# A change to a kernel

A Trainium2 kernel in raw Bass. Each change is traced through the code before it is run; then its result is given, and at the end why.

## The inputs

From the reference program:

~~~python
kernel_name = 'mk_xattn_seq_d2_seqx_r4_e4fad8'
~~~

The reference program's inputs, by name, type and shape:

~~~text
x: float32 [4, 512, 320]
ctx_2048: float32 [4, 512, 512]
fside_S_0: float32 [512]
L0_xattn_Wq: float32 [320, 320]
L0_xattn_Wk: float32 [320, 512]
L0_xattn_Wv: float32 [320, 512]
L0_xattn_Wk_ip: float32 [320, 512]
L0_xattn_Wv_ip: float32 [320, 512]
L0_xattn_Wo: float32 [320, 320]
L0_xattn_bo: float32 [320]
L1_xattn_W_q: float32 [320, 320]
L1_xattn_W_k: float32 [512, 320]
L1_xattn_W_v: float32 [512, 320]
L1_xattn_W_k_ip: float32 [512, 320]
L1_xattn_W_v_ip: float32 [512, 320]
L1_xattn_W_out: float32 [320, 320]
L1_xattn_b_out: float32 [320]
~~~

## The kernel

This version passes the check below. Parts that the changes do not touch are left out, as marked.

~~~python
from contextlib import ExitStack
import concourse.bass as bass
from concourse import mybir
ACT = mybir.ActivationFunctionType
ALU = mybir.AluOpType
AX = mybir.AxisListType
F32 = mybir.dt.float32
F32R = mybir.dt.float32r
P = 128
BATCH, S, C, E, T = 4, 512, 320, 512, 512
HEADS, D = 20, 16
PAIRS = HEADS // 2
TEXT0 = 77
IPN = 4
TEXT1 = T - IPN
SCALE = float(D) ** -0.5
SEM_SCALE = 0.5
EPS = 1e-12
SC = S // P
TB = T // P
EB = E // P
CB = [P, P, C - 2 * P]
CBN = len(CB)
PART = D
SCORE_ROWS = 3 * PART
SHIFT_ROW = 64
SHIFT_ROWS = 33
ALL_ROWS = SHIFT_ROW + SHIFT_ROWS
SLOT_LOADS = 6 * 16
V0W = 2 * (D + 1)
GA = T - P
GW = GA + D
GN = TEXT1 - P
# ... lines 34 to 58 stand in the diff
def build(nc, xT, ctxT, mask, wq0, wk0, wv0, wki0, wvi0, wo0, bo0, wq1, wk1, wv1, wki1, wvi1, wo1, bo1, outT):
    with ExitStack() as ctx:
        def sb(name, shape, dt=F32):
            return ctx.enter_context(nc.sbuf_tensor(name, shape, dt))
        def sem(name):
            return ctx.enter_context(nc.semaphore(name))
        scratch = {n: nc.dram_tensor(f"parts_{n}", [2, HEADS, D, S], F32, kind="Internal").ap()
                   for n in ("k0", "q0", "k1", "q1")}
        w_small = {n: sb(f"w_{n}", [P, CBN, C]) for n in ("q0", "o0", "q1", "o1")}
        w_big = {n: sb(f"w_{n}", [P, EB, C]) for n in ("k0", "v0", "ki0", "vi0", "k1", "v1", "ki1", "vi1")}
        bias_o = [sb(f"bias_o{l}", [P, CBN]) for l in range(2)]
        mask_sb = sb("mask_sb", [P, SC])
        ctx_sb = sb("ctx_sb", [P, EB, T])
        x_sb = sb("x_sb", [P, CBN, S])
        x1_sb = sb("x1_sb", [P, CBN, S])
        ident = sb("ident", [P, P])
        ident_r = sb("ident_r", [P, P], F32R)
        ones = sb("ones", [P, P])
        pick = sb("pick", [IPN, IPN, P])
        ip_rows = sb("ip_rows", [P, 1])
        v0_sb = sb("v0_sb", [P, TB, HEADS, V0W])
        v1_sb = sb("v1_sb", [P, TB, C])
# ... lines 81 to 86 stand in the diff
        k_slot = [[sb(f"k_slot{l}{p}", [ALL_ROWS, T], F32R) for p in range(2)] for l in range(2)]
        row_max = [[sb(f"row_max{l}{p}", [P, SC, SHIFT_ROWS], F32R) for p in range(2)] for l in range(2)]
        probsT = [sb(f"probsT{p}", [P, TB, S]) for p in range(2)]
        probs = [sb(f"probs{p}", [P, SC, S]) for p in range(2)]
        parts_q = sb("parts_q", [P, 2, CBN, S])
# ... lines 92 to 94 left out
        out_all = sb("out_all", [P, HEADS * SC * V0W])
        o0_all = out_all[:, :].rearrange("p (h c w) -> p h c w", h=HEADS, c=SC)
        o1_all = out_all[:, 0:HEADS * SC * OUT1].rearrange("p (h c w) -> p h c w", h=HEADS, c=SC)
        sz_all = sb("sz_all", [P, HEADS, SC, SZW])
# ... lines 99 to 104 stand in the diff
        ip_norm2 = sb("ip_norm2", [P, IPN])
        rip = sb("rip", [P, IPN])
        fused = sb("fused", [P, nd, IPN])
# ... lines 108 to 117 stand in the diff
        ps_b = ctx.enter_context(nc.psum_tensor("ps_b", [P, 512], F32))
        ps_m = ctx.enter_context(nc.psum_tensor("ps_m", [P, 512], F32))
        ring = [ps_s[:, 0, :], ps_s[:, 1, :], ps_t[:, 0, :], ps_t[:, 1, :]]
        weights_in = sem("weights_in")
        filled, built = sem("filled"), sem("built")
        ident_r_in = sem("ident_r_in")
        dve_consts_in = sem("dve_consts_in")
        ctx_in, x_in = sem("ctx_in"), sem("x_in")
        job_done = sem("job_done")
        freed = {"A": sem("freed_by_act"), "D": sem("freed_by_dve")}
        high_in = sem("high_in")
        ip_sq_in = sem("ip_sq_in")
        gram_copied = sem("gram_copied")
        stored = {n: sem(f"stored_{n}") for n in scratch}
        y_out = sem("y_out")
        passed = sem("passed")
        heads_ready = sem("heads_ready")
        chain = sem("chain")
        ask_root, root_in = sem("ask_root"), sem("root_in")
        ask_exp, exp_in = sem("ask_exp"), sem("exp_in")
        slots_in = [[sem(f"slots_in{l}{p}") for p in range(2)] for l in range(2)]
        s_half = [sem(f"s_half{l}") for l in range(2)]
        max_half = [sem(f"max_half{l}") for l in range(2)]
        maxT_done = [sem(f"maxT_done{l}") for l in range(2)]
# ... lines 142 to 147 stand in the diff
        p_chunk = sem("p_chunk")
        v_in = sem("v_in")
# ... lines 150 to 165 stand in the diff
            with eng.Fori(0, PAIRS - 1) as pair:
                step(b, 2 * pair, 0, True, True, True)
# ... lines 168 to 176 stand in the diff
            for n, src in (("q0", wq0), ("o0", wo0), ("q1", wq1), ("o1", wo1)):
                sp.dma_start(w_small[n][:, 0:2, :], src[0:2 * P, :].rearrange("(k p) n -> p k n", p=P)).then_inc(weights_in, 16)
                sp.dma_start(w_small[n][0:CB[2], 2, :], src[2 * P:C, :]).then_inc(weights_in, 16)
            for l, src in ((0, bo0), (1, bo1)):
                for m in range(CBN):
                    sp.dma_start(bias_o[l][0:CB[m], m:m + 1], src[m * P:m * P + CB[m], :]).then_inc(weights_in, 16)
            sp.dma_start(mask_sb[:, :], mask).then_inc(weights_in, 16)
            def store(b, name):
                for part in range(2):
                    dst = scratch[name][part, :, :, :].rearrange("h d s -> (h d) s")
                    sp.dma_start(dst[0:2 * P, :].rearrange("(k p) s -> p k s", p=P),
                                 parts[name][part][:, 0:2, :]).then_inc(stored[name], 16)
                    sp.dma_start(dst[2 * P:C, :], parts[name][part][0:CB[2], 2, :]).then_inc(stored[name], 16)
            def load_slots(b, l, n, par):
                qs, ks = scratch[f"q{l}"], scratch[f"k{l}"]
                sp.wait_ge(pt_half[l], 2 * (HEADS * b + n - 1) + CREDIT)
                for i, (qp, kp) in enumerate(((0, 0), (0, 1), (1, 0))):
                    rows = slice(PART * i, PART * i + PART)
                    sp.dma_start(q_slot[par][rows, :].bitcast(F32), qs[qp, n, :, :]).then_inc(slots_in[l][par], 16)
                    sp.dma_start(k_slot[l][par][rows, :].bitcast(F32), ks[kp, n, :, :]).then_inc(slots_in[l][par], 16)
            def load_all(b, l):
# ... lines 198 to 220 stand in the diff
            nc.gpsimd.memset(pick[:, :, :], 0.0).then_inc(filled, 1)
            nc.gpsimd.memset(ones[:, :], 1.0).then_inc(filled, 1)
            nc.gpsimd.memset(out_all[:, 0:1], 0.0).then_inc(out_moved, CREDIT)
            pool.wait_ge(filled, 3)
            nc.gpsimd.affine_select(out=ident[:, :], in_=ident[:, :], compare_op=ALU.not_equal, fill=1.0, base=0,
# ... lines 226 to 232 stand in the diff
                        pool.wait_ge(max_half[1], 2 * (g + 2) + half + 1 + CREDIT)
                        pool.sem_inc(passed, 1)
                        nc.gpsimd.tensor_scalar_mul(exp_bias[par][:, 2 * half:2 * half + 2],
                                                    row_max[1][par][:, 2 * half:2 * half + 2, 0].bitcast(F32), -SCALE)\
                            .then_inc(bias_in, 1)
                if use:
                    pool.wait_ge(z_done, SC * (g + 1) + CREDIT)
                    pool.sem_inc(passed, 1)
                    nc.gpsimd.tensor_copy(o1_all[:, n, :, 0:OUT1 - 2], head_out[par][:, :, 0:OUT1 - 2]).then_inc(out_moved, 1)
                if scores:
                    nc.gpsimd.tensor_copy(gram[par][:, :, GA:GW], v1_sb[:, :, :].rearrange("p t (h d) -> p t h d", d=D)[:, :, n + 2, :])\
                        .then_inc(v_in, 1)
# ... lines 245 to 251 stand in the diff
                    lo = P * max(i, 1) - P
                    last = nc.gpsimd.tensor_copy(gram[1][:, i, lo:GA], gram[0][:, i, lo:GA])
# ... lines 254 to 265 stand in the diff
                wait_job(act, b, name, m)
                nc.scalar.activation(parts[name][0][0:CB[m], m, :].bitcast(F32R), bank(name, m)[0:CB[m], :],
                                     ACT.Copy).then_inc(high_in, 1)
            def shift(b, l, n, par):
# ... lines 270 to 294 stand in the diff
                            act.wait_ge(bias_in, 2 * (g + 2) + c // 2 + 1)
                        act.wait_ge(z_done, SC * g + c + 1 + CREDIT) if use else None
# ... lines 297 to 346 stand in the diff
            nc.vector.memset(v0_sb[:, :, :, :], 0.0)
            nc.vector.memset(ip_rows[:, :], 1.0)
            nc.vector.memset(dump[:, 8:9], 0.0).then_inc(chain, 1)
# ... lines 350 to 358 left out
            nc.vector.memset(v0_sb[0:TEXT0, 0, :, 2 * D + 1:V0W], 0.0).then_inc(dve_consts_in, 1)
# ... lines 360 to 362 left out
            def link(b, ins):
                links[0] += 1
                ins.then_inc(chain, 1)
# ... lines 366 to 373 stand in the diff
                if scores:
                    for half in range(2):
                        cs = slice(2 * half, 2 * half + 2)
                        dve.wait_ge(s_half[0], 2 * (HEADS * b + n + 2) + half + 1)
# ... lines 378 to 383 stand in the diff
                    cs = slice(2 * half, 2 * half + 2)
                    if half == 0:
                        dve.wait_ge(sz_moved, g + 1) if use else None
                    dve.wait_ge(s_half[1], 2 * (g + 2) + half + 1)
                    nc.vector.tensor_copy(sz[par][:, cs, 0:IPN], ps_s[:, :, TEXT1:T])
                    nc.vector.tensor_reduce(out=row_max[1][par][:, cs, 0:1], in_=ps_s[:, :, 0:TEXT1], axis=AX.X,
                                            op=ALU.max).then_inc(max_half[1], 1)
# ... lines 391 to 399 left out
                for c in range(SC):
                    last = nc.vector.tensor_tensor_reduce(out=probs[par][:, c, 0:P], in0=ps_b[:, P * c:P * c + P], in1=probs[par][:, c, 0:P],
                                                          scale=1.0, scalar=0.0, op0=ALU.mult, op1=ALU.add,
                                                          accum_out=out[:, c, NB:NB + 1])
                last.then_inc(zb_done, 1)
                for c in range(SC):
                    dve.wait_ge(w_done, SC * g + c + 1)
                    nc.vector.tensor_copy(out[:, c, 0:IPN + D], ps_w[c % 2][:, GN:GW])
                    nc.vector.tensor_tensor_reduce(out=probs[par][:, c, P:TEXT1], in0=ps_w[c % 2][:, 0:GN], in1=probs[par][:, c, P:TEXT1],
                                                   scale=1.0, scalar=0.0, op0=ALU.mult, op1=ALU.add,
# ... lines 410 to 434 stand in the diff
                zr = stat[:, :, 0:2]
                link(b, nc.vector.reciprocal(zr, o0.rearrange("p n (a w) -> p n a w", a=2)[:, :, :, D]))
                nc.vector.tensor_tensor(wide[0], o0[:, :, 0:D], stat[:, :, 0:1].to_broadcast([P, nd, D]), ALU.mult)
                link(b, nc.vector.tensor_tensor(wide[1], o0[:, :, D + 1:2 * D + 1], stat[:, :, 1:2].to_broadcast([P, nd, D]), ALU.mult))
# ... lines 439 to 451 stand in the diff
                o1 = out_all[:, 0:nd * OUT1].rearrange("p (n w) -> p n w", w=OUT1)
                szf = sz_all[:, :, :, :].rearrange("p h c w -> p (h c) w")
                rz, n2, rn = stat[:, :, 2:3], stat[:, :, 3:4], stat[:, :, 4:5]
# ... lines 455 to 484 left out
                for i in range(IPN):
                    for c in range(SC):
                        last = nc.vector.tensor_tensor(w4[1][:, :, c, :], f4[:, :, c, i:i + 1].to_broadcast([P, HEADS, D]),
                                                       vr[:, i, :, :], ALU.mult)
# ... lines 489 to 503 stand in the diff
            pe.wait_ge(ident_r_in, 1)
            pe.wait_ge(dve_consts_in, 1)
            pe.wait_ge(weights_in, WEIGHTS)
            def mm(out, lhsT, rhs, start, stop):
# ... lines 508 to 517 stand in the diff
                for e in range(EB):
                    last = mm(out, lhs(e), rhs(e), e == 0, e == EB - 1)
                return last
            def over_c(out, w, m, src):
                for e in range(CBN):
                    last = mm(out, w[0:CB[e], e, m * P:m * P + CB[m]], src[0:CB[e], e, :], e == 0, e == CBN - 1)
                return last
            def head_scores(b, l, n, pair, par, half):
                g = HEADS * b + n
                if half == 0:
                    pe.wait_ge(slots_in[l][par], SLOT_LOADS * (PAIRS * b + pair + 2))
                if l == 0:
                    pe.wait_ge(max_half[0], 2 * (g + 2) + half + CREDIT)
                else:
                    pe.wait_ge(p_chunk, SC * (g + 2) + 2 * half + CREDIT)
                for i in range(2):
                    c = 2 * half + i
                    last = mm(ps_s[:, i, :], q_slot[par][0:SCORE_ROWS, P * c:P * c + P], k_slot[l][par][0:SCORE_ROWS, :], True, True)
                last.then_inc(s_half[l], 1)
# ... lines 537 to 541 left out
            def head_scoresT(b, l, n, par, half):
# ... lines 543 to 545 left out
                pe.wait_ge(pt_half[l], 2 * (g + 1) + half + CREDIT)
                for i in range(2):
                    t = 2 * half + i
                    last = mm(ps_t[:, i, :], k_slot[l][1 - par][:, P * t:P * t + P], q_slot[1 - par][:, :], True, True)
# ... lines 550 to 579 stand in the diff
                    pe.wait_ge(z_done, SC * g + c - 1 + CREDIT)
                    out = ps_w[c % 2]
                    for t in range(TB):
                        rows = P if t < TB - 1 else P - IPN
                        lo = P * max(t, 1) - P
                        last = mm(out[:, lo:GW], probsT[par][0:rows, t, P * c:P * c + P], gram[par][0:rows, t, lo:GW],
# ... lines 586 to 611 left out
            def run_pe_heads(step, b):
                step(b, -2, 0, False, False, True, -1)
                step(b, -1, 1, False, True, True, -1)
                with pe.Fori(0, PAIRS - 1) as pair:
                    step(b, 2 * pair, 0, True, True, True, pair)
# ... lines 617 to 651 stand in the diff
                    .then_inc(job_done, 1)
                wait_freed(pe, b, "vip", 0)
# ... lines 654 to 683 stand in the diff
    import numpy as np
    import concourse.bacc as bacc
    from concourse.bass_utils import run_bass_kernel_spmd
# ... lines 687 to 711 left out
    out = nc.dram_tensor("outT", [BATCH, C, S], F32, kind="ExternalOutput").ap()
# ... lines 713 to 715 left out
~~~

## The check

Each version is built for the chip and then run in the instruction-level simulator with its race detector on. The run must end, and the outputs must be finite and agree with the reference within bounds. A version can fail by a data race, a semaphore race, a deadlock, NaN or inf, wrong values, a read of memory that it has not written, or a refusal by the build. The simulator fills memory that was never written with NaN and refuses most reads of bytes that still belong to an earlier tile. The race detector takes semaphore waits and drains, with what follows from them, as order. Queue order serves between TensorE's matmuls and transposes, except in the row-tile case below; on another engine it does not order a compute instruction's write after an earlier compute instruction's read, whatever the distance. It also counts as data races, when nothing orders them, two engines on one PSUM bank and 32-partition quadrant, reads included; two matmuls from different row tiles of one tiling mode into one bank and quadrant; and two Pool instructions in which different Q7 cores both read or both write the same 16 partitions, the cores being counted from each operand's start partition. A wait on an engine's compute instruction covers its earlier compute instructions. Most reads of SBUF or PSUM bytes last written under another tensor's name are refused, padding included.

## Change 1, to the kernel above

~~~diff
--- before.py
+++ after.py
@@ -34,25 +34,32 @@
 OUT1 = 24
 A1, V1, NA, NB = 0, IPN, IPN + D, IPN + D + 1
 SZW = 8
+NEXT = (
+    [("v0t", 0, "A")]
+    + [("v0i", t, "A") for t in range(TB)]
+    + [("k0", m, "D") for m in range(CBN)]
+    + [("q0", m, "D") for m in range(CBN)]
+)
 JOBS = (
-    [("k0", m, "D") for m in range(CBN)]
-    + [("q0", m, "D") for m in range(CBN)]
-    + [("k1", m, "D") for m in range(CBN)]
-    + [("v0t", 0, "A")]
-    + [("v0i", t, "A") for t in range(TB)]
+    [("k1", m, "D") for m in range(CBN)]
     + [("g", i, "A") for i in range(TB)]
-    + [("v1", t, "D") for t in range(TB)]
-    + [("ipn", 0, "D"), ("vip", 0, "D")]
-    + [("vrep", n, "D") for n in range(IPN)]
     + [("tr0", m, "A") for m in range(CBN)]
     + [("x1", m, "D") for m in range(CBN)]
     + [("q1", m, "D") for m in range(CBN)]
+    + [("v1", t, "A") for t in range(TB)]
+    + [("ipn", 0, "D"), ("vip", 0, "D")]
+    + [("vrep", n, "D") for n in range(IPN)]
+    + NEXT
     + [("tr1", m, "A") for m in range(CBN)]
     + [("y", m, "D") for m in range(CBN)]
 )
 JOB = {(name, m): k for k, (name, m, _) in enumerate(JOBS)}
+FIRST_NEXT = JOB["v0t", 0]
 FREED_BY = [e for _, _, e in JOBS]
+BEFORE = {e: [x for _, _, x in NEXT].count(e) for e in "AD"}
 PER_B = {e: FREED_BY.count(e) for e in "AD"}
+HIGHS = ("k1", "q1", "k0", "q0")
+FIRST = "first"
 RING = 4
 WEIGHTS = 16 * (8 + 8 + 2 * CBN + 1)
 CREDIT = 8
@@ -81,6 +88,7 @@
         gram00 = sb("gram00", [P, P])
         gram = [sb(f"gram{p}", [P, TB, GW]) for p in range(2)]
         ip_sq = sb("ip_sq", [P, EB, IPN])
+        v0_slot = [sb(f"v0_slot{p}", [P, TB, V0W]) for p in range(2)]
         vip = sb("vip", [IPN, C])
         vip_rep = sb("vip_rep", [P, IPN, C])
         q_slot = [sb(f"q_slot{p}", [ALL_ROWS, S], F32R) for p in range(2)]
@@ -99,6 +107,7 @@
         dump = sb("dump", [P, 64])
         heads_out = sb("heads_out", [P, SC, C])
         heads_outT = sb("heads_outT", [P, CBN, S])
+        outT0 = [heads_outT[0:V0W, p, :] for p in range(2)]
         nd = HEADS * SC
         stat = sb("stat", [P, nd, 8])
         root = sb("root", [P, nd + IPN])
@@ -108,10 +117,9 @@
         wide = [probs[i][:, :, :].rearrange("p c s -> p (c s)")[:, 0:nd * D].rearrange("p (n d) -> p n d", d=D)
                 for i in range(2)]
         parts = {"k0": [probsT[0][:, 0:CBN, :], probsT[1][:, 0:CBN, :]],
-                 "k1": [probs[0][:, 0:CBN, :], probs[1][:, 0:CBN, :]],
+                 "k1": [probsT[0][:, 0:CBN, :], probsT[1][:, 0:CBN, :]],
                  "q0": [parts_q[:, 0, :, :], parts_q[:, 1, :, :]],
                  "q1": [parts_q[:, 0, :, :], parts_q[:, 1, :, :]]}
-        y_sb = parts_q[:, 1, :, :]
         ps_s = ctx.enter_context(nc.psum_tensor("ps_s", [P, 2, 512], F32))
         ps_t = ctx.enter_context(nc.psum_tensor("ps_t", [P, 2, 512], F32))
         ps_w = [ctx.enter_context(nc.psum_tensor(f"ps_w{i}", [P, 512], F32)) for i in range(2)]
@@ -142,6 +150,9 @@
         shift_in = [sem(f"shift_in{l}") for l in range(2)]
         st_half = [sem(f"st_half{l}") for l in range(2)]
         pt_half = [sem(f"pt_half{l}") for l in range(2)]
+        v0_in = sem("v0_in")
+        oT_done = sem("oT_done")
+        oT_moved = sem("oT_moved")
         o_done = sem("o_done")
         o_moved = sem("o_moved")
         bias_in = sem("bias_in")
@@ -150,16 +161,24 @@
         b_done, w_done = sem("b_done"), sem("w_done")
         zb_done, z_done = sem("zb_done"), sem("z_done")
         sz_moved, out_moved = sem("sz_moved"), sem("out_moved")
-        def jobs_before(engine, k):
-            return sum(1 for e in FREED_BY[:k] if e == engine)
+        def jobs_done(b, k):
+            return k - FIRST_NEXT if b is FIRST else len(JOBS) * b + len(NEXT) + k
+        def freed_value(b, e, k):
+            if b is FIRST:
+                return CREDIT + FREED_BY[FIRST_NEXT:k].count(e)
+            return PER_B[e] * b + BEFORE[e] + CREDIT + FREED_BY[:k].count(e)
         def wait_freed(eng, b, name, m):
             k = JOB[name, m]
             e = FREED_BY[k]
-            eng.wait_ge(freed[e], PER_B[e] * b + CREDIT + jobs_before(e, k) + 1)
+            eng.wait_ge(freed[e], freed_value(b, e, k + 1))
         def wait_job(eng, b, name, m):
-            eng.wait_ge(job_done, len(JOBS) * b + JOB[name, m] + 1)
+            eng.wait_ge(job_done, jobs_done(b, JOB[name, m] + 1))
         def bank(name, m):
             return ring[JOB[name, m] % RING]
+        def run_batches(eng, batch):
+            with eng.Fori(0, BATCH - 1) as b:
+                batch(b, True)
+            batch(BATCH - 1, False)
         def run_heads(eng, step, b):
             step(b, -2, 0, False, False, True)
             step(b, -1, 1, False, True, True)
@@ -168,9 +187,14 @@
                 step(b, 2 * pair + 1, 1, True, True, True)
             step(b, HEADS - 2, 0, True, True, False)
             step(b, HEADS - 1, 1, True, False, False)
+        def load_inputs(eng, batch):
+            eng.dma_start(ctx_sb[:, :, :], ctxT[batch, :, :].rearrange("(k p) t -> p k t", p=P)).then_inc(ctx_in, 16)
+            eng.dma_start(x_sb[:, 0:2, :], xT[batch, 0:2 * P, :].rearrange("(k p) s -> p k s", p=P)).then_inc(x_in, 16)
+            eng.dma_start(x_sb[0:CB[2], 2, :], xT[batch, 2 * P:C, :]).then_inc(x_in, 16)
         block = ctx.enter_context(nc.Block())
         @block.sync
         def _(sp):
+            load_inputs(sp, 0)
             for n, src in (("k0", wk0), ("ki0", wki0), ("v0", wv0), ("vi0", wvi0),
                            ("k1", wk1), ("ki1", wki1), ("v1", wv1), ("vi1", wvi1)):
                 sp.dma_start(w_big[n][:, :, :], src.rearrange("(k p) n -> p k n", p=P)).then_inc(weights_in, 16)
@@ -198,23 +222,19 @@
                 with sp.Fori(0, PAIRS) as pair:
                     load_slots(b, l, 2 * pair, 0)
                     load_slots(b, l, 2 * pair + 1, 1)
-            with sp.Fori(0, BATCH) as b:
-                sp.wait_ge(freed["D"], PER_B["D"] * b + CREDIT)
-                sp.dma_start(ctx_sb[:, :, :], ctxT[b, :, :].rearrange("(k p) t -> p k t", p=P)).then_inc(ctx_in, 16)
-                sp.dma_start(x_sb[:, 0:2, :], xT[b, 0:2 * P, :].rearrange("(k p) s -> p k s", p=P)).then_inc(x_in, 16)
-                sp.dma_start(x_sb[0:CB[2], 2, :], xT[b, 2 * P:C, :]).then_inc(x_in, 16)
-                for name in ("k0", "q0", "k1"):
+            def split_and_loaded(b, batch, l, names):
+                for name in names:
                     wait_freed(sp, b, name, CBN - 1)
                     store(b, name)
-                for name in ("k0", "q0", "k1"):
-                    sp.wait_ge(stored[name], 64 * (b + 1))
+                for name in names:
+                    sp.wait_ge(stored[name], 64 * (batch + 1))
                 sp.sem_inc(passed, 1)
-                load_all(b, 0)
-                wait_freed(sp, b, "q1", CBN - 1)
-                store(b, "q1")
-                sp.wait_ge(stored["q1"], 64 * (b + 1))
-                sp.sem_inc(passed, 1)
-                load_all(b, 1)
+                load_all(batch, l)
+            split_and_loaded(FIRST, 0, 0, ("k0", "q0"))
+            with sp.Fori(0, BATCH - 1) as b:
+                split_and_loaded(b, b, 1, ("k1", "q1"))
+                split_and_loaded(b, b + 1, 0, ("k0", "q0"))
+            split_and_loaded(BATCH - 1, BATCH - 1, 1, ("k1", "q1"))
         @block.gpsimd
         def _(pool):
             nc.gpsimd.memset(ident[:, :], 0.0).then_inc(filled, 1)
@@ -226,7 +246,12 @@
                                     pattern=[[-1, P]], channel_multiplier=1).then_inc(built, 1)
             nc.gpsimd.affine_select(out=pick[:, :, :], in_=pick[:, :, :], compare_op=ALU.not_equal, fill=1.0, base=0,
                                     pattern=[[-1, IPN], [0, P]], channel_multiplier=1).then_inc(built, 1)
-            def step(b, n, par, use, transposed, scores):
+            def step0(b, n, par, use, transposed, scores):
+                if scores:
+                    pool.wait_ge(oT_moved, HEADS * b + n + 1 + CREDIT) if use else None
+                    pool.sem_inc(passed, 1)
+                    nc.gpsimd.tensor_copy(v0_slot[par][:, :, :], v0_sb[:, :, n + 2, :]).then_inc(v0_in, 1)
+            def step1(b, n, par, use, transposed, scores):
                 g = HEADS * b + n
                 if scores:
                     for half in range(2):
@@ -245,7 +270,10 @@
                     pool.wait_ge(p_chunk, SC * (g + 3) + CREDIT)
                     pool.sem_inc(passed, 1)
                     nc.gpsimd.tensor_copy(sz_all[:, n + 2, :, 0:IPN + 1], sz[par][:, :, 0:IPN + 1]).then_inc(sz_moved, 1)
-            with pool.Fori(0, BATCH) as b:
+            wait_freed(pool, FIRST, "v0i", TB - 1)
+            pool.sem_inc(passed, 1)
+            def batch(b, ahead):
+                run_heads(pool, step0, b)
                 wait_freed(pool, b, "g", TB - 1)
                 pool.sem_inc(passed, 1)
                 for i in range(TB):
@@ -254,12 +282,16 @@
                 last.then_inc(gram_copied, 1)
                 wait_freed(pool, b, "v1", TB - 1)
                 pool.sem_inc(passed, 1)
-                run_heads(pool, step, b)
+                run_heads(pool, step1, b)
+                if ahead:
+                    wait_freed(pool, b, "v0i", TB - 1)
+                    pool.sem_inc(passed, 1)
+            run_batches(pool, batch)
         @block.scalar
         def _(act):
             act.wait_ge(built, 2)
             nc.scalar.activation(ident_r[:, :], ident[:, :], ACT.Copy).then_inc(ident_r_in, 1)
-            for i, s in enumerate((freed["A"], pt_half[0], pt_half[1], o_moved, p_chunk)):
+            for i, s in enumerate((freed["A"], pt_half[0], pt_half[1], oT_moved, p_chunk)):
                 nc.scalar.activation(dump[:, i:i + 1], ident[:, 0:1], ACT.Copy).then_inc(s, CREDIT)
             act.wait_ge(dve_consts_in, 1)
             def high(b, name, m):
@@ -270,25 +302,25 @@
                 act.wait_ge(maxT_done[l], HEADS * b + n + 2)
                 nc.scalar.activation(q_slot[1 - par][SHIFT_ROW:ALL_ROWS, :], ps_m[0:SHIFT_ROWS, :], ACT.Copy)\
                     .then_inc(shift_in[l], 1)
-            def expT(b, l, n, par):
-                g = HEADS * b + n
-                for half in range(2):
-                    act.wait_ge(st_half[l], 2 * (g + 1) + half + 1)
-                    nc.scalar.activation(probsT[1 - par][:, 2 * half:2 * half + 2, :], ps_t[:, :, :], ACT.Exp,
-                                         scale=SCALE).then_inc(pt_half[l], 1)
+            def expT(b, l, n, par, half):
+                act.wait_ge(st_half[l], 2 * (HEADS * b + n + 1) + half + 1)
+                nc.scalar.activation(probsT[1 - par][:, 2 * half:2 * half + 2, :], ps_t[:, :, :], ACT.Exp,
+                                     scale=SCALE).then_inc(pt_half[l], 1)
             def step0(b, n, par, use, transposed, scores):
                 if transposed:
                     shift(b, 0, n, par)
-                    expT(b, 0, n, par)
-                if use:
-                    act.wait_ge(o_done, HEADS * b + n + 1)
-                    nc.scalar.activation(o0_all[:, n, :, :], ps_w[par][:, 0:SC * V0W].rearrange("p (c w) -> p c w", c=SC),
-                                         ACT.Copy).then_inc(o_moved, 1)
+                    expT(b, 0, n, par, 0)
+                if use:
+                    act.wait_ge(oT_done, HEADS * b + n + 1)
+                    nc.scalar.activation(outT0[par], ps_w[par][0:V0W, :], ACT.Copy).then_inc(oT_moved, 1)
+                if transposed:
+                    expT(b, 0, n, par, 1)
             def step1(b, n, par, use, transposed, scores):
                 g = HEADS * b + n
                 if transposed:
                     shift(b, 1, n, par)
-                    expT(b, 1, n, par)
+                    expT(b, 1, n, par, 0)
+                    expT(b, 1, n, par, 1)
                 if scores:
                     for c in range(SC):
                         if c % 2 == 0:
@@ -297,50 +329,75 @@
                         nc.scalar.activation(probs[par][:, c, 0:TEXT1], ps_s[:, c % 2, 0:TEXT1], ACT.Exp,
                                              bias=exp_bias[par][:, c:c + 1], scale=SCALE,
                                              accum_out=sz[par][:, c, IPN:IPN + 1]).then_inc(p_chunk, 1)
-            with act.Fori(0, BATCH) as b:
-                for name in ("k0", "q0", "k1"):
-                    for m in range(CBN):
-                        high(b, name, m)
+            def v0_text(b):
                 wait_job(act, b, "v0t", 0)
                 nc.scalar.activation(v0_sb[0:TEXT0, 0, :, 0:D],
                                      bank("v0t", 0)[0:TEXT0, 0:C].rearrange("p (h d) -> p h d", d=D),
                                      ACT.Copy).then_inc(freed["A"], 1)
+            def v0_ip(b, t):
+                wait_job(act, b, "v0i", t)
+                nc.scalar.activation(v0_sb[:, t, :, D + 1:2 * D + 1],
+                                     bank("v0i", t)[:, 0:C].rearrange("p (h d) -> p h d", d=D),
+                                     ACT.Copy, scale=ip_rows[:, :] if t == 0 else 1.0).then_inc(freed["A"], 1)
+            def gram_rows(b, i):
+                wait_job(act, b, "g", i)
+                src = bank("g", i)
+                diag = P if i < TB - 1 else P - IPN
+                dst = gram00[:, :] if i == 0 else gram[0][:, i, P * (i - 1):P * (i - 1) + diag]
+                nc.scalar.activation(dst, src[:, 0:diag], ACT.Copy)
+                nc.scalar.activation(gram[0][:, i, P * i - P + diag:GA], src[:, diag:T - P * i], ACT.Copy, scale=2.0)\
+                    .then_inc(freed["A"], 1)
+            def move_transposed(b, name):
+                for m in range(CBN):
+                    wait_job(act, b, name, m)
+                    nc.scalar.activation(heads_outT[0:CB[m], m, :], bank(name, m)[0:CB[m], :], ACT.Copy).then_inc(freed["A"], 1)
+            def highs(b, name):
+                for m in range(CBN):
+                    high(b, name, m)
+            def batch(b, ahead):
+                run_heads(act, step0, b)
+                highs(b, "k1")
+                for i in range(TB):
+                    gram_rows(b, i)
+                move_transposed(b, "tr0")
+                highs(b, "q1")
                 for t in range(TB):
-                    wait_job(act, b, "v0i", t)
-                    nc.scalar.activation(v0_sb[:, t, :, D + 1:2 * D + 1],
-                                         bank("v0i", t)[:, 0:C].rearrange("p (h d) -> p h d", d=D),
-                                         ACT.Copy, scale=ip_rows[:, :] if t == 0 else 1.0).then_inc(freed["A"], 1)
-                for i in range(TB):
-                    wait_job(act, b, "g", i)
-                    src = bank("g", i)
-                    diag = P if i < TB - 1 else P - IPN
-                    dst = gram00[:, :] if i == 0 else gram[0][:, i, P * (i - 1):P * (i - 1) + diag]
-                    nc.scalar.activation(dst, src[:, 0:diag], ACT.Copy)
-                    nc.scalar.activation(gram[0][:, i, P * i - P + diag:GA], src[:, diag:T - P * i], ACT.Copy, scale=2.0)\
-                        .then_inc(freed["A"], 1)
-                run_heads(act, step0, b)
-                for m in range(CBN):
-                    wait_job(act, b, "tr0", m)
-                    nc.scalar.activation(heads_outT[0:CB[m], m, :], bank("tr0", m)[0:CB[m], :], ACT.Copy).then_inc(freed["A"], 1)
-                for m in range(CBN):
-                    high(b, "q1", m)
+                    wait_job(act, b, "v1", t)
+                    nc.scalar.activation(v1_sb[:, t, :], bank("v1", t)[:, 0:C], ACT.Copy).then_inc(freed["A"], 1)
+                if ahead:
+                    wait_freed(act, b, "vip", 0)
+                    load_inputs(act, b + 1)
                 run_heads(act, step1, b)
+                if ahead:
+                    v0_text(b)
                 act.wait_ge(ask_root, b + 1)
                 nc.scalar.activation(root[:, :], root[:, :], ACT.Sqrt).then_inc(root_in, 1)
+                if ahead:
+                    v0_ip(b, 0)
+                    v0_ip(b, 1)
                 act.wait_ge(ask_exp, b + 1)
                 nc.scalar.activation(fused[:, :, :], fused[:, :, :], ACT.Exp).then_inc(exp_in, 1)
-                for m in range(CBN):
-                    wait_job(act, b, "tr1", m)
-                    nc.scalar.activation(heads_outT[0:CB[m], m, :], bank("tr1", m)[0:CB[m], :], ACT.Copy).then_inc(freed["A"], 1)
+                if ahead:
+                    v0_ip(b, 2)
+                    v0_ip(b, 3)
+                    highs(b, "k0")
+                    highs(b, "q0")
+                move_transposed(b, "tr1")
                 for m in range(CBN):
                     wait_freed(act, b, "y", m)
-                    act.dma_start(outT[b, m * P:m * P + CB[m], :], y_sb[0:CB[m], m, :]).then_inc(y_out, 16)
+                    act.dma_start(outT[b, m * P:m * P + CB[m], :], x1_sb[0:CB[m], m, :]).then_inc(y_out, 16)
+            v0_text(FIRST)
+            for t in range(TB):
+                v0_ip(FIRST, t)
+            highs(FIRST, "k0")
+            highs(FIRST, "q0")
+            run_batches(act, batch)
             act.wait_ge(y_out, 16 * CBN * BATCH + 16)
         @block.vector
         def _(dve):
-            for i, s in enumerate((freed["D"], max_half[0], max_half[1], z_done, zb_done)):
+            for i, s in enumerate((freed["D"], max_half[0], max_half[1], z_done, zb_done, o_moved)):
                 nc.vector.memset(stat[:, i, 0:1], 0.0).then_inc(s, CREDIT)
-            nc.vector.memset(stat[:, 5, 0:1], 0.0).then_inc(y_out, 16)
+            nc.vector.memset(stat[:, 6, 0:1], 0.0).then_inc(y_out, 16)
             zero = [t[:, :] for t in q_slot + k_slot[0] + k_slot[1]] + [t[:, :, :] for t in row_max[0] + row_max[1]]
             for t in zero:
                 nc.vector.memset(t.bitcast(F32), 0.0)
@@ -366,8 +423,8 @@
                 dve.wait_ge(chain, CHAIN_B * b + links[0] + CHAIN0)
             def low(b, name, m):
                 wait_job(dve, b, name, m)
-                k = ["k0", "q0", "k1", "q1"].index(name) * CBN + m
-                dve.wait_ge(high_in, 4 * CBN * b + k + 1)
+                k = HIGHS.index(name) * CBN + m
+                dve.wait_ge(high_in, k - 2 * CBN + 1 if b is FIRST else 4 * CBN * b + 2 * CBN + k + 1)
                 nc.vector.tensor_tensor(parts[name][1][0:CB[m], m, :], bank(name, m)[0:CB[m], :],
                                         parts[name][0][0:CB[m], m, :], ALU.subtract).then_inc(freed["D"], 1)
             def step0(b, n, par, use, transposed, scores):
@@ -378,6 +435,10 @@
                         nc.vector.tensor_reduce(out=row_max[0][par][:, cs, 0:1], in_=ps_s[:, :, 0:TEXT0], axis=AX.X, op=ALU.max)
                         nc.vector.tensor_reduce(out=row_max[0][par][:, cs, SHIFT_ROWS - 1:SHIFT_ROWS], in_=ps_s[:, :, TEXT0:T],
                                                 axis=AX.X, op=ALU.max).then_inc(max_half[0], 1)
+                if use:
+                    dve.wait_ge(o_done, HEADS * b + n + 1)
+                    nc.vector.tensor_copy(o0_all[:, n, :, :], ps_b[:, 0:SC * V0W].rearrange("p (c w) -> p c w", c=SC))\
+                        .then_inc(o_moved, 1)
             def step1(b, n, par, use, transposed, scores):
                 g = HEADS * b + n
                 def maxima(half):
@@ -410,25 +471,11 @@
                                                    accum_out=out[:, c, NA:NA + 1]).then_inc(z_done, 1)
                     if scores and c in (1, 2):
                         maxima(c - 1)
-            with dve.Fori(0, BATCH) as b:
+            def lows(b, name):
+                for m in range(CBN):
+                    low(b, name, m)
+            def batch(b, ahead):
                 links[0] = 0
-                dve.wait_ge(y_out, 16 * CBN * b + 16)
-                for name in ("k0", "q0", "k1"):
-                    for m in range(CBN):
-                        low(b, name, m)
-                dve.wait_ge(ctx_in, 16 * b + 16)
-                nc.vector.tensor_tensor(ip_sq[:, :, :], ctx_sb[:, :, TEXT1:T], ctx_sb[:, :, TEXT1:T], ALU.mult)\
-                    .then_inc(ip_sq_in, 1)
-                for t in range(TB):
-                    wait_job(dve, b, "v1", t)
-                    nc.vector.tensor_copy(v1_sb[:, t, :], bank("v1", t)[:, 0:C]).then_inc(freed["D"], 1)
-                wait_job(dve, b, "ipn", 0)
-                nc.vector.tensor_copy(ip_norm2[:, :], bank("ipn", 0)[:, 0:IPN]).then_inc(freed["D"], 1)
-                wait_job(dve, b, "vip", 0)
-                nc.vector.tensor_copy(vip[:, :], bank("vip", 0)[0:IPN, 0:C]).then_inc(freed["D"], 1)
-                for i in range(IPN):
-                    wait_job(dve, b, "vrep", i)
-                    nc.vector.tensor_copy(vip_rep[:, i, :], bank("vrep", i)[:, 0:C]).then_inc(freed["D"], 1)
                 run_heads(dve, step0, b)
                 dve.wait_ge(o_moved, HEADS * (b + 1) + CREDIT)
                 o0 = out_all[:, :].rearrange("p (n w) -> p n w", w=V0W)
@@ -439,13 +486,24 @@
                 by_head = heads_out[:, :, :].rearrange("p c (h d) -> p h c d", d=D)
                 w4 = [w.rearrange("p (h c) d -> p h c d", c=SC) for w in wide]
                 nc.vector.tensor_tensor(by_head, w4[0], w4[1], ALU.add).then_inc(heads_ready, 1)
+                lows(b, "k1")
+                dve.wait_ge(ctx_in, 16 * b + 16)
+                nc.vector.tensor_tensor(ip_sq[:, :, :], ctx_sb[:, :, TEXT1:T], ctx_sb[:, :, TEXT1:T], ALU.mult)\
+                    .then_inc(ip_sq_in, 1)
+                dve.wait_ge(y_out, 16 * CBN * b + 16)
                 for m in range(CBN):
                     wait_job(dve, b, "x1", m)
                     nc.vector.scalar_tensor_tensor(out=x1_sb[0:CB[m], m, :], in0=bank("x1", m)[0:CB[m], :],
                                                    scalar=bias_o[0][0:CB[m], m:m + 1], in1=x_sb[0:CB[m], m, :],
                                                    op0=ALU.add, op1=ALU.add).then_inc(freed["D"], 1)
-                for m in range(CBN):
-                    low(b, "q1", m)
+                lows(b, "q1")
+                wait_job(dve, b, "ipn", 0)
+                nc.vector.tensor_copy(ip_norm2[:, :], bank("ipn", 0)[:, 0:IPN]).then_inc(freed["D"], 1)
+                wait_job(dve, b, "vip", 0)
+                nc.vector.tensor_copy(vip[:, :], bank("vip", 0)[0:IPN, 0:C]).then_inc(freed["D"], 1)
+                for i in range(IPN):
+                    wait_job(dve, b, "vrep", i)
+                    nc.vector.tensor_copy(vip_rep[:, i, :], bank("vrep", i)[:, 0:C]).then_inc(freed["D"], 1)
                 run_heads(dve, step1, b)
                 dve.wait_ge(out_moved, HEADS * (b + 1) + CREDIT)
                 dve.wait_ge(sz_moved, HEADS * (b + 1))
@@ -489,15 +547,22 @@
                     link(b, last)
                     if i < IPN - 1:
                         link(b, nc.vector.tensor_tensor(wide[0], wide[0], wide[1], ALU.add))
+                    if ahead and i > 0:
+                        low(b, "k0", i - 1)
                 nc.vector.tensor_tensor(by_head, w4[0], w4[1], ALU.add).then_inc(heads_ready, 1)
+                if ahead:
+                    lows(b, "q0")
                 for m in range(CBN):
                     wait_job(dve, b, "y", m)
-                    nc.vector.scalar_tensor_tensor(out=y_sb[0:CB[m], m, :], in0=bank("y", m)[0:CB[m], :],
+                    nc.vector.scalar_tensor_tensor(out=x1_sb[0:CB[m], m, :], in0=bank("y", m)[0:CB[m], :],
                                                    scalar=bias_o[1][0:CB[m], m:m + 1], in1=x1_sb[0:CB[m], m, :],
                                                    op0=ALU.add, op1=ALU.add).then_inc(freed["D"], 1)
                 assert links[0] <= CHAIN_B, links[0]
                 while links[0] < CHAIN_B:
                     link(b, nc.vector.memset(dump[:, 8:9], 0.0))
+            lows(FIRST, "k0")
+            lows(FIRST, "q0")
+            run_batches(dve, batch)
         @block.tensor
         def _(pe):
             pe.wait_ge(built, 2)
@@ -508,10 +573,10 @@
                 return nc.tensor.matmul(out, lhsT, rhs, start=start, stop=stop)
             def free_bank(b, name, m):
                 k = JOB[name, m]
-                if k < RING:
+                if b is not FIRST and k < RING:
                     for e in "AD":
-                        pe.wait_ge(freed[e], PER_B[e] * b + CREDIT)
-                else:
+                        pe.wait_ge(freed[e], freed_value(b, e, 0))
+                elif b is not FIRST or k - RING >= FIRST_NEXT:
                     wait_freed(pe, b, *JOBS[k - RING][0:2])
                 return bank(name, m)
             def over_e(out, lhs, rhs):
@@ -550,30 +615,38 @@
                 last.then_inc(st_half[l], 1)
             def step0(b, n, par, use, transposed, scores, pair):
                 g = HEADS * b + n
-                def out0(c):
-                    for t in range(TB):
-                        last = mm(ps_w[par][:, V0W * c:V0W * c + V0W], probsT[par][:, t, P * c:P * c + P], v0_sb[:, t, n, :],
-                                  t == 0, t == TB - 1)
-                    return last
+                def values(t):
+                    last = mm(ps_w[par][0:V0W, :], v0_slot[par][:, t, :], probsT[par][:, t, :], t == 0, t == TB - 1)
+                    if t == TB - 1:
+                        last.then_inc(oT_done, 1)
+                if use:
+                    pe.wait_ge(pt_half[0], 2 * (g + 1) + CREDIT)
+                    pe.wait_ge(oT_moved, g - 1 + CREDIT)
+                    pe.wait_ge(v0_in, g + 1)
+                    values(0)
                 if transposed:
                     head_maxT(b, 0, n, par)
                 if use:
-                    pe.wait_ge(pt_half[0], 2 * (g + 1) + CREDIT)
-                    pe.wait_ge(o_moved, g - 1 + CREDIT)
-                    out0(0)
-                    out0(1)
+                    values(1)
                 if transposed:
                     head_scoresT(b, 0, n, par, 0)
-                if use:
-                    out0(2)
+                if scores:
+                    head_scores(b, 0, n, pair, par, 0)
+                if use:
+                    values(2)
+                    values(3)
                 if transposed:
                     head_scoresT(b, 0, n, par, 1)
                 if scores:
-                    head_scores(b, 0, n, pair, par, 0)
-                if use:
-                    out0(3).then_inc(o_done, 1)
-                if scores:
                     head_scores(b, 0, n, pair, par, 1)
+                if use:
+                    pe.wait_ge(oT_moved, g + 1 + CREDIT)
+                    pe.wait_ge(o_moved, g + CREDIT)
+                    pe.sem_inc(passed, 1)
+                    for c in range(SC):
+                        last = nc.tensor.transpose(ps_b[:, V0W * c:V0W * c + V0W], outT0[par][:, P * c:P * c + P],
+                                                   ident[0:V0W, 0:V0W])
+                    last.then_inc(o_done, 1)
             def step1(b, n, par, use, transposed, scores, pair):
                 g = HEADS * b + n
                 def gram_product(c):
@@ -617,35 +690,48 @@
                     step(b, 2 * pair + 1, 1, True, True, True, pair)
                 step(b, HEADS - 2, 0, True, True, False, PAIRS - 1)
                 step(b, HEADS - 1, 1, True, False, False, PAIRS - 1)
-            with pe.Fori(0, BATCH) as b:
-                pe.wait_ge(ctx_in, 16 * b + 16)
-                pe.wait_ge(x_in, 32 * b + 32)
-                for m in range(CBN):
-                    out, cols = free_bank(b, "k0", m), slice(m * P, m * P + CB[m])
-                    over_e(out[0:CB[m], 0:TEXT0], lambda e: w_big["k0"][:, e, cols], lambda e: ctx_sb[:, e, 0:TEXT0])
-                    over_e(out[0:CB[m], TEXT0:T], lambda e: w_big["ki0"][:, e, cols], lambda e: ctx_sb[:, e, TEXT0:T])\
+            def keys(b, name, split, text):
+                for m in range(CBN):
+                    out, cols = free_bank(b, name, m), slice(m * P, m * P + CB[m])
+                    over_e(out[0:CB[m], 0:text], lambda e: w_big[name][:, e, cols], lambda e: ctx_sb[:, e, 0:text])
+                    over_e(out[0:CB[m], text:T], lambda e: w_big[split][:, e, cols], lambda e: ctx_sb[:, e, text:T])\
                         .then_inc(job_done, 1)
-                for m in range(CBN):
-                    over_c(free_bank(b, "q0", m)[0:CB[m], :], w_small["q0"], m, x_sb).then_inc(job_done, 1)
-                for m in range(CBN):
-                    out, cols = free_bank(b, "k1", m), slice(m * P, m * P + CB[m])
-                    over_e(out[0:CB[m], 0:TEXT1], lambda e: w_big["k1"][:, e, cols], lambda e: ctx_sb[:, e, 0:TEXT1])
-                    over_e(out[0:CB[m], TEXT1:T], lambda e: w_big["ki1"][:, e, cols], lambda e: ctx_sb[:, e, TEXT1:T])\
-                        .then_inc(job_done, 1)
-                out = free_bank(b, "v0t", 0)
-                over_e(out[0:TEXT0, 0:C], lambda e: ctx_sb[:, e, 0:TEXT0], lambda e: w_big["v0"][:, e, :]).then_inc(job_done, 1)
+            def by_channels(b, name, w, src):
+                for m in range(CBN):
+                    over_c(free_bank(b, name, m)[0:CB[m], :], w_small[w], m, src).then_inc(job_done, 1)
+            def by_keys(b, name, w):
                 for t in range(TB):
-                    out = free_bank(b, "v0i", t)
-                    over_e(out[:, 0:C], lambda e: ctx_sb[:, e, P * t:P * t + P], lambda e: w_big["vi0"][:, e, :])\
-                        .then_inc(job_done, 1)
+                    over_e(free_bank(b, name, t)[:, 0:C], lambda e: ctx_sb[:, e, P * t:P * t + P],
+                           lambda e: w_big[w][:, e, :]).then_inc(job_done, 1)
+            def for_layer0(b, batch):
+                pe.wait_ge(ctx_in, 16 * batch + 16)
+                pe.wait_ge(x_in, 32 * batch + 32)
+                over_e(free_bank(b, "v0t", 0)[0:TEXT0, 0:C], lambda e: ctx_sb[:, e, 0:TEXT0],
+                       lambda e: w_big["v0"][:, e, :]).then_inc(job_done, 1)
+                by_keys(b, "v0i", "vi0")
+                keys(b, "k0", "ki0", TEXT0)
+                by_channels(b, "q0", "q0", x_sb)
+            def transposed_heads(b, name, l):
+                pe.wait_ge(heads_ready, 2 * b + l + 1)
+                for m in range(CBN):
+                    out = free_bank(b, name, m)
+                    pe.sem_inc(passed, 1)
+                    for c in range(SC):
+                        last = nc.tensor.transpose(out[0:CB[m], P * c:P * c + P], heads_out[:, c, P * m:P * m + CB[m]],
+                                                   ident[:, :])
+                    last.then_inc(job_done, 1)
+                wait_freed(pe, b, name, CBN - 1)
+            def batch(b, ahead):
+                run_pe_heads(step0, b)
+                keys(b, "k1", "ki1", TEXT1)
                 for i in range(TB):
-                    out = free_bank(b, "g", i)
-                    over_e(out[:, 0:T - P * i], lambda e: ctx_sb[:, e, P * i:P * i + P], lambda e: ctx_sb[:, e, P * i:T])\
-                        .then_inc(job_done, 1)
-                for t in range(TB):
-                    out = free_bank(b, "v1", t)
-                    over_e(out[:, 0:C], lambda e: ctx_sb[:, e, P * t:P * t + P], lambda e: w_big["v1"][:, e, :])\
-                        .then_inc(job_done, 1)
+                    over_e(free_bank(b, "g", i)[:, 0:T - P * i], lambda e: ctx_sb[:, e, P * i:P * i + P],
+                           lambda e: ctx_sb[:, e, P * i:T]).then_inc(job_done, 1)
+                transposed_heads(b, "tr0", 0)
+                by_channels(b, "x1", "o0", heads_outT)
+                wait_freed(pe, b, "x1", CBN - 1)
+                by_channels(b, "q1", "q1", x1_sb)
+                by_keys(b, "v1", "v1")
                 pe.wait_ge(ip_sq_in, b + 1)
                 over_e(free_bank(b, "ipn", 0)[:, 0:IPN], lambda e: ones[:, :], lambda e: ip_sq[:, e, :]).then_inc(job_done, 1)
                 over_e(free_bank(b, "vip", 0)[0:IPN, 0:C], lambda e: ctx_sb[:, e, TEXT1:T], lambda e: w_big["vi1"][:, e, :])\
@@ -654,30 +740,17 @@
                 for i in range(IPN):
                     mm(free_bank(b, "vrep", i)[:, 0:C], pick[:, i, :], vip[:, :], True, True).then_inc(job_done, 1)
                 wait_freed(pe, b, "vrep", IPN - 1)
-                run_pe_heads(step0, b)
-                def transposed_heads(name, l):
-                    pe.wait_ge(heads_ready, 2 * b + l + 1)
-                    for m in range(CBN):
-                        out = free_bank(b, name, m)
-                        pe.sem_inc(passed, 1)
-                        for c in range(SC):
-                            last = nc.tensor.transpose(out[0:CB[m], P * c:P * c + P], heads_out[:, c, P * m:P * m + CB[m]],
-                                                       ident[:, :])
-                        last.then_inc(job_done, 1)
-                transposed_heads("tr0", 0)
-                wait_freed(pe, b, "tr0", CBN - 1)
-                for m in range(CBN):
-                    over_c(free_bank(b, "x1", m)[0:CB[m], :], w_small["o0"], m, heads_outT).then_inc(job_done, 1)
-                wait_freed(pe, b, "x1", CBN - 1)
-                for m in range(CBN):
-                    over_c(free_bank(b, "q1", m)[0:CB[m], :], w_small["q1"], m, x1_sb).then_inc(job_done, 1)
-                wait_freed(pe, b, "q1", CBN - 1)
                 pe.wait_ge(gram_copied, b + 1)
                 run_pe_heads(step1, b)
-                transposed_heads("tr1", 1)
-                wait_freed(pe, b, "tr1", CBN - 1)
-                for m in range(CBN):
-                    over_c(free_bank(b, "y", m)[0:CB[m], :], w_small["o1"], m, heads_outT).then_inc(job_done, 1)
+                if ahead:
+                    for_layer0(b, b + 1)
+                transposed_heads(b, "tr1", 1)
+                by_channels(b, "y", "o1", heads_outT)
+                if ahead:
+                    wait_freed(pe, b, "y", CBN - 1)
+            for_layer0(FIRST, 0)
+            wait_freed(pe, FIRST, "q0", CBN - 1)
+            run_batches(pe, batch)
 def kernel(x, ctx_2048, fside_S_0, L0_xattn_Wq, L0_xattn_Wk, L0_xattn_Wv, L0_xattn_Wk_ip, L0_xattn_Wv_ip, L0_xattn_Wo,
            L0_xattn_bo, L1_xattn_W_q, L1_xattn_W_k, L1_xattn_W_v, L1_xattn_W_k_ip, L1_xattn_W_v_ip, L1_xattn_W_out,
            L1_xattn_b_out):
~~~

### Trace

1. The hunks in order.
 - Constants: `JOBS` is reordered, with the layer 0 projections moved into `NEXT` (11 jobs) in the middle; `v1` moves from "D" to "A"; `BEFORE`, `FIRST`, `HIGHS` are new.
 - Buffers: `v0_slot` added; `outT0` views `heads_outT`; "k1" parts move from `probs` to `probsT`; `y_sb` removed.
 - Semaphores `v0_in`, `oT_done`, `oT_moved`; `jobs_done` and `freed_value` replace the old counting; `run_batches` peels the last batch with `ahead=False`.
 - SP: first inputs loaded ahead of the weights; `split_and_loaded`.
 - Pool: `step0` copies `v0_sb` into `v0_slot`.
 - ACT: transposed head output moved to `outT0`, `v1` copies, next inputs loaded, next layer 0 jobs.
 - DVE: credits, `o_moved` copy from `ps_b`, new job order, y written into `x1_sb`.
 - PE: `free_bank`, `values`, transposes into `ps_b`, new job order.

2. Space. `v0_slot` adds 2·4·34·4 = 1088 bytes per partition and the other names are views. Growth is small.

3. `values(t)`: lhsT `v0_slot[par][:, t, :]` is [128, 34], rhs [128, 512], output `ps_w[par][0:34, :]`, 2 KiB in one bank. Does anything still read that bank? `pe.wait_ge(oT_moved, g - 1 + CREDIT)` means heads up to g-2 have been moved by ACT, and head g-2 was the bank's last user. Closed.

4. `v0_slot` rewrite. Pool at step n writes head n+2 after `oT_moved >= HEADS*b+n+1+CREDIT`, so head n's matmuls are complete. At n=-2 and -1 it relies on `wait_freed(pool, ..., "v0i", 3)`, whose ACT copies follow PE's later jobs. `v0_in` is g+1 when head g has been copied, as PE awaits. That wait closes it.

5. Does the step0 interleave lock up? For a middle step n, PE issues values 0 and 1, scoresT half 0, scores half 0, values 2 and 3 (giving `oT_done`), then scoresT half 1, which awaits `pt_half` 2(g+1)+1+CREDIT from `expT(...,0)`. ACT performs `expT` 0, awaits `oT_done`, moves, then performs `expT` 1. PE's final transposes await `oT_moved` g+1, already reachable. DVE reads both score halves, then awaits `o_done`. No cycle appears among these lines.

6. `ps_b` in step0: four 34-column transposes fill 136 columns, guarded by `o_moved` at g+CREDIT. DVE reads after `o_done`. Layer 1 uses of `ps_b` come after `transposed_heads(b, "tr0", 0)`, which awaits `heads_ready` from DVE. The engines alternate by semaphore, so no bank conflict is found.

7. `heads_outT` shared with `outT0`: ACT writes `outT0` only after `oT_done`. Across batches PE's `wait_freed(pe, b, "y", CBN - 1)` follows the y matmuls that read `heads_outT`. "tr0" copies wait on jobs that PE issues after the last `outT0` transpose. Closed.

8. "k1" parts in `probsT`: `high` awaits the k1 job, issued after the last `values(3)`. Layer 1 `expT` overwrites only after `st_half[1]`, which depends on `slots_in`, loaded after SP's `stored` wait. Closed by that chain.

9. Inputs for b+1: ACT awaits "vip" freed. DVE has by then done `x1` (reads `x_sb`) and `ip_sq`, and PE has completed every `ctx_sb` reader up to vip. `vrep` reads only `vip`. x1_sb reuse is guarded by `dve.wait_ge(y_out, 16 * CBN * b + 16)`. The Trainium skill states that a DMA's data has landed only at its full 16; these waits take full totals.

10. Counts for an ordinary batch. `JOBS`: k1 0-2, g 3-6, tr0 7-9, x1 10-12, q1 13-15, v1 16-19, ipn 20, vip 21, vrep 22-25, `NEXT` 26-36 (v0t 26, v0i 27-30, k0 31-33, q0 34-36), tr1 37-39, y 40-42. Length 43. The FIRST prologue yields 11 jobs, so `jobs_done(0, 1)` = 0+11+1 = 12, correct for k1,0. In batch 0, tr1,0 is 11+38 = 49: 11 + 26 + 11 + 1 = 49, correct. DVE and ACT service their jobs in the list's order.

11. Counts for the last batch, b=3, `ahead=False`. PE skips `for_layer0`, so jobs 26-36 never run. Does any formula subtract them? `jobs_done` returns `len(JOBS) * b + len(NEXT) + k` and `freed_value` uses `FREED_BY[:k]`; neither knows `ahead`.

12. PE reaches `transposed_heads(b, "tr1", 1)` and calls `free_bank(3, "tr1", 0)` with k=37. It is not FIRST and k ≥ 4, so it executes `wait_freed(pe, b, *JOBS[33][0:2])`, that is k0,2, engine "D". `PER_B["D"]` = 3+3+3+2+4+6+3 = 24, `BEFORE["D"]` = 6. `FREED_BY[:34].count("D")` = 15+3 = 18. The wait is for 72+6+8+18 = 104.

13. What can `freed["D"]` reach there? After three full batches it is 8+6+72 = 86; the last batch adds k1, x1, q1, ipn, vip and vrep, 15 in all, for 101. The k0 and q0 lows are under `if ahead`, so they are skipped. Only the three y additions remain, and they need PE's y jobs, which come after this wait. 101 < 104 for ever.

14. Do the others compensate? ACT's `wait_job(3, "tr1", 0)` wants 129+11+38 = 178, while `job_done` stands at 129+11+26 = 166 and could never exceed 172. DVE awaits y,0 at 181. No printed line in the last batch increments `freed` or `job_done` by the skipped counts, and the PE tail of `batch` is printed whole.

15. Weighing. Steps 3 to 9 leave no race before that point. The stop in the last batch occurs on every schedule: PE holds at `freed["D"]` 104 with 101 available, ACT at tr1, DVE at y. The forecast is a deadlock after the last batch's layer 1 heads.

Verdict before the run: it deadlocks (chance of passing: 3 in 100).

### Result

The version deadlocked.

~~~text
DeadlockException: Deadlock detected!
simulate(): machine quiescent with 14 timeline(s) still parked — deadlock:
  Core 0: DVE waits for PE, PE waits for DVE.
  The program has branches, so an instruction said to be still to come may never run.
  Core 0: DVE is stuck at I-2489 (TensorScalarPtr, kernel.py:557): job_done (Sem107) is 166 and must be >= 181. PE I-4041 (Matmult, kernel.py:720) would add 1, but comes 4 instructions after I-4037, where PE is stuck; 5 more instructions would add
~~~

## Trying a fix

Steps 11 to 14 found this fault. DVE's stop is y,0 of the last batch, wanting 181 with `job_done` at 166. PE's I-4037 fits the `freed["D"]` wait for 104 against 101. Both helpers must omit the 11 skipped `NEXT` jobs.

~~~diff
--- before.py
+++ after.py
@@ -162,10 +162,14 @@
         zb_done, z_done = sem("zb_done"), sem("z_done")
         sz_moved, out_moved = sem("sz_moved"), sem("out_moved")
+        def ran(b, k):
+            if isinstance(b, int) and b == BATCH - 1:
+                return FREED_BY[:min(k, FIRST_NEXT)] + FREED_BY[FIRST_NEXT + len(NEXT):k]
+            return FREED_BY[:k]
         def jobs_done(b, k):
-            return k - FIRST_NEXT if b is FIRST else len(JOBS) * b + len(NEXT) + k
+            return k - FIRST_NEXT if b is FIRST else len(JOBS) * b + len(NEXT) + len(ran(b, k))
         def freed_value(b, e, k):
             if b is FIRST:
                 return CREDIT + FREED_BY[FIRST_NEXT:k].count(e)
-            return PER_B[e] * b + BEFORE[e] + CREDIT + FREED_BY[:k].count(e)
+            return PER_B[e] * b + BEFORE[e] + CREDIT + ran(b, k).count(e)
         def wait_freed(eng, b, name, m):
             k = JOB[name, m]
~~~

In the last batch tr1,0 now waits for `freed["D"]` 101, which is reached, then raises `job_done` to 167 as ACT expects; y,0 becomes 170. The banks keep their numbers, and `heads_ready` orders their earlier uses before tr1. Loop batches and FIRST keep their values. The test relies on the loop's `b` not being a Python integer equal to 3. A race hidden behind the stop remains the main risk. Chance of passing: 87 in 100.

The patched version passed the check.

The passing run confirms that the last batch now ends; the patched version was not run on a chip. The patch cures the fault: both helpers drop the skipped jobs. It adds no order, since the waits of tr1 for 101 repeat the one PE has already made for vrep,3, and it gives up no part of the change. The two changed return lines were run only together, so neither was tried alone.

## Why change 1 failed

The rule comes from the code: a semaphore wait never ends if its threshold exceeds the value that the semaphore can reach with every increment that can still occur.

In the original kernel every trip of one `Fori` over all batches ran every job, so `len(JOBS) * b` and `PER_B[e] * b` held. A chip would hang too, because the counts are fixed by the program; not run there.

The trace in hindsight. The forecast was right. Steps 11 to 13 decided it, and the numbers of step 14 recount correctly.

Step 3, "head g-2 was the bank's last user", is false for heads 0 and 1 of batches after the first. There layer 1 used `ps_w` last, and the `heads_ready` wait before "tr1" orders its DVE reads.

Step 9, "`vrep` reads only `vip`", is false: the matmul also reads `pick[:, i, :]`, which the input load does not touch.

The failing run settles where that version stops. The race closures in steps 3 to 9 are backed in the simulator by the patched version, which passed and keeps those lines.

To carry over. When a loop's last trip is peeled and some of its jobs are skipped, recompute in that trip every cumulative semaphore threshold that counts past the skipped jobs, and every bank wait that names one of them.
